# A change to a kernel

A Trainium2 kernel in raw Bass. Each change is traced through the code before it is run; then its result is given, and at the end why.

## The inputs

From the reference program:

~~~python
kernel_name = 'mk_gnn_resnorm_d2_gnn_r8_8ad2d4'
~~~

The reference program's inputs, by name, type and shape:

~~~text
x: float32 [6250, 256]
src: int32 [200000]
dst: int32 [200000]
edge_weight: float32 [200000]
L0_gnn_W: float32 [256, 256]
L1_gnn_Wp: float32 [256, 20]
L1_gnn_bp: float32 [20]
L1_gnn_gp: float32 [20]
L1_gnn_betap: float32 [20]
L1_gnn_Wk: float32 [400, 256]
L1_gnn_bk: float32 [256]
L1_gnn_gk: float32 [256]
L1_gnn_betak: float32 [256]
L1_gnn_We: float32 [512, 1]
L1_gnn_be: float32 [1]
L1_gnn_Wn: float32 [256, 256]
L1_gnn_bn: float32 [256]
L1_gnn_W_ih: float32 [768, 256]
L1_gnn_W_hh: float32 [768, 256]
L1_gnn_b_ih: float32 [768]
L1_gnn_b_hh: float32 [768]
L1_gnn_g_ln: float32 [256]
L1_gnn_beta_ln: float32 [256]
L1_gnn_Wc: float32 [512, 256]
L1_gnn_bc: float32 [256]
L1_gnn_gc: float32 [256]
L1_gnn_betac: float32 [256]
~~~

## The kernel

This version passes the check below. Parts that the changes do not touch are left out, as marked.

~~~python
from contextlib import ExitStack
import concourse.bass as bass
from concourse import mybir
P = 128
D = 256
K = 20
G = 4
GE = G * P
EPS = 1e-5
FAR = 1 << 24
MSG = D + 1
KA = K + 1
ROW = D + 1 + KA + 1
PS0, NA0 = D + 1, ROW - 1
HC = D + 1
# ... lines 16 to 19 left out
SG = 16
# ... lines 21 to 27 left out
AX_X = mybir.AxisListType.X
F32 = mybir.dt.float32
F32R = mybir.dt.float32r
I32 = mybir.dt.int32
U32 = mybir.dt.uint32
U8 = mybir.dt.uint8
ENG = mybir.EngineType
class Chain:
# ... lines 36 to 44 left out
    def loop_ended(self, start, n, per):
        assert self.taken == per, (self.taken, per)
        self.done = start + n * per
def at(a, i, n=1, step=1):
    if isinstance(i, int):
        return a[:, i * step:i * step + n]
    return a[:, bass.ds(i * step, n)]
def is_zero(i):
    return isinstance(i, int) and i == 0
def rows(a, i, n=P):
    return a[i * P:i * P + n, :] if isinstance(i, int) else a[bass.ds(i * P, n), :]
def gnn_program(nc, io, V, E, EP):
    NT = -(-V // P)
    VL = V - (NT - 1) * P
    NB = NT + NT % 2
    ET = E // EP
# ... lines 61 to 66 stand in the diff
    LO = 32
    HI = -(-(NT * P) // (BN * LO))
    BP = HI * LO
    NS = -(-((E + P * NBK) // P) // (SG * UN)) * UN
    TE = NS * SG
    BLK = E // P + 1
    MP = -(-TE // P)
    TM = MP * P
# ... lines 75 to 77 left out
    assert BP == TSR * TSC and RB * RES <= BP and NBK <= RB * RES and TE - SG >= (E + P * NBK) // P
    NA = NT * MSG
    MASKW = -(-NB * ET // 4)
    SPARE = max(MASKW, NA + G * MSG)
    assert E == EP * ET and ET == SL * SC and GP <= P and EP <= P and NB <= P
    with ExitStack() as ctx:
        def sb(name, shape, dt=F32):
            return ctx.enter_context(nc.sbuf_tensor(name, shape, dt))
        def sem(name):
            return ctx.enter_context(nc.semaphore(name))
        erec_dram = nc.dram_tensor("erec_dram", [BLK * P, 2], F32).ap()
        tile_dram = nc.dram_tensor("tile_dram", [TM], I32).ap()
        tilef_dram = nc.dram_tensor("tilef_dram", [2, TM], F32).ap()
        first_dram = nc.dram_tensor("first_dram", [2, BP], F32).ap()
        sums_of_dram = nc.dram_tensor("sums_of_dram", [BP * BN], F32).ap()
        m_dram = nc.dram_tensor("m_dram", [NT * P, KA * HC], F32).ap()
        hist_dram = nc.dram_tensor("hist_dram", [(NS - 1) * QN, 2 * MSG], F32).ap()
        rec_dram = nc.dram_tensor("rec_dram", [E + GE, 4], F32).ap()
        slot_dram = nc.dram_tensor("slot_dram", [EP, ET], F32).ap()
        msg_dram = nc.dram_tensor("msg_dram", [E + GE, MSG], F32).ap()
        tab_dram = nc.dram_tensor("tab_dram", [NT * P, ROW], F32).ap()
# ... lines 99 to 106 stand in the diff
            used = [0]
            def cut(*shape):
                n = 1
                for s in shape:
                    n *= s
                v = arena[:, used[0]:used[0] + n]
                used[0] += n
                if len(shape) == 2:
                    v = v.rearrange("p (a b) -> p a b", a=shape[0])
                if len(shape) == 3:
                    v = v.rearrange("p (a b c) -> p a b c", a=shape[0], b=shape[1])
                return v
            return cut
# ... lines 120 to 129 stand in the diff
        oh_lo, oh_hi = c(2, SC, LO), c(2, SC, HI)
        diag, per_hi, spread = c(4, HI), c(HI), c(HI, LO)
        bcnt, bend, tend, short_b, next_b, tiles_i = [c(BP) for _ in range(6)]
        tjunk = [c(BP) for _ in range(3)]
        tbk, tblock, tnode = [c(MP) for _ in range(3)]
        trow_i = c(MP).bitcast(I32)
        c = cutter(arena_n[:, 2 * NA - 2000:])
# ... lines 137 to 143 stand in the diff
        lo_f, hi_f = scan
        lohi_i = prod[0].bitcast(I32)
        recs = arena_r[0:EP, 0:4 * ET]
        erecs = arena_r[0:EP, 4 * ET:6 * ET]
        falls = erecs[:, 0:ET]
        c = cutter(arena_r)
        src_of, local_of = c(TE).bitcast(I32), c(TE)
        m_row = c(TE)[0:1].bitcast(I32)
        mark = arena_r[:, 3 * TE:]
        c = cutter(mark)
        oh_t = c(2, GE)
        c = cutter(mark)
        block_recs = c(4, P, 2)
        c = cutter(mark)
# ... lines 158 to 164 stand in the diff
        c = cutter(arena_e)
        dst_i, src_i = c(ET)[0:EP].bitcast(I32), c(ET)[0:EP].bitcast(I32)
        w_f, dloc = c(ET)[0:EP], c(ET)[0:EP]
        src_slot = c(ET)[0:EP]
        c = cutter(arena_e)
        next_slot, running = c(NT * P)[0:1], c(4)[0:1]
        some_dst, some_slot = c(ET)[0:1].bitcast(I32), c(ET)[0:1]
        slot_f = arena_e[0:EP, 0:ET]
# ... lines 173 to 180 stand in the diff
        assert KA * HC <= 4 * G * MSG + 4 * NX
        c = cutter(arena_n)
        feat, m_ring = c(UN, SG, ROW), c(SG, HC)
        prods, prods_t = c(2, G * KM), c(2, 4 * P)
        lgm, e1, cm, cb, cx, ex_c = [c(P) for _ in range(6)]
        hrow = arena_n[:, 0:2 * NA]
        c = cutter(arena_e)
        hgb = c(2, SG, MSG + 1)
        ps_k, ps_c = c(MSG), c(MSG)
        c = cutter(arena_e)
        gln_b, bln_b, gc_b, bc_b, ctx_f, wa, wb, ya, yb, outb = [c(D) for _ in range(10)]
        xf, xr = [[c(D) for _ in range(2)] for _ in range(2)]
        cat, tr4, cat_t, rz, bias_r, brz_r, bcr_r = c(2 * D), c(4 * P), c(4 * P), c(2 * D), c(4 * D), c(2 * D), c(D)
# ... lines 194 to 214 stand in the diff
        tix = sb("tix", [P, MP])
        lo_mask, hi_mask = sb("lo_mask", [P, LO]), sb("hi_mask", [P, 4])
        digit_i, digit_f = sb("digit_i", [P, 2], I32), sb("digit_f", [P, 2])
        idxq = sb("idxq", [P, 4, G], I32)
        idxs = sb("idxs", [P, UN, SG], I32)
        sloc_i = sb("sloc_i", [P, G], I32)
        wt_b = sb("wt_b", [1, ROW])
# ... lines 222 to 227 left out
        block_of, node_of = sb("block_of", [P, MP], I32), sb("node_of", [P, MP])
# ... lines 229 to 243 left out
        pool_steps, dve_steps, act_steps = sem("pool_steps"), sem("dve_steps"), sem("act_steps")
# ... lines 245 to 247 left out
        s_map, s_mapst, s_mapld = sem("tile_map_ready"), sem("maps_stored"), sem("tile_map_loaded")
# ... lines 249 to 254 left out
        s_rowld, s_recs = sem("rows_and_left_loaded"), sem("records_loaded")
# ... lines 256 to 259 left out
        m_out = [sem(f"m_scattered{q}") for q in range(4)]
# ... lines 261 to 303 left out
        HEAD = 4
        def last_loop(engine, body, before=None, after=None):
# ... lines 306 to 309 left out
            with engine.Fori(0, pairs) as it:
# ... lines 311 to 315 left out
                after(pairs)
            for t in range(1 + 2 * pairs, NT):
# ... lines 318 to 331 stand in the diff
            return recq[:, u, :].rearrange("p (j f) -> p j f", f=4)
        def over_nodes(a):
            return a.unsqueeze(2).broadcast_to([P, G, P])
        iota_g = iota[:, :].unsqueeze(1).broadcast_to([P, G, P])
        def grouped(a):
            return a.rearrange("p (j n) -> p j n", j=G)
        def past(engine, sem, n):
            if not isinstance(n, int) or n > 0:
                engine.wait_ge(sem, n)
        def own(a):
            return a[:, 0:4 * (GE // 4 + BN)].rearrange("p (s x) -> p s x", s=ST)[:, :, 0:GE // 4].rearrange(
# ... lines 343 to 355 left out
        def earlier(it, main, n):
            g, u, _ = main
# ... lines 358 to 360 left out
        def _(sp):
            sp.dma_start(dst_i, io["dst"].rearrange("(p t) -> p t", p=EP)).then_inc(s_in, 16)
            sp.dma_start(next_i[0:EP - 1, :], io["dst"].rearrange("(p t) -> p t", p=EP)[1:EP, 0:1],
                         allow_slow_non_contiguous=True).then_inc(s_in, 16)
            sp.dma_start(src_i, io["src"].rearrange("(p t) -> p t", p=EP)).then_inc(s_in, 16)
            sp.dma_start(w_f, io["edge_weight"].rearrange("(p t) -> p t", p=EP)).then_inc(s_in, 16)
            def map_edge_tiles():
                sp.wait_ge(s_tmap, 1)
                sp.dma_start(tile_dram.rearrange("(p m) -> p m", p=P), trow_i).then_inc(s_mapst, 16)
                for i, m in enumerate((tbk, tnode)):
                    sp.dma_start(tilef_dram[i].rearrange("(p m) -> p m", p=P), m).then_inc(s_mapst, 16)
                for i, m in enumerate((tjunk[0], tend)):
                    sp.dma_start(first_dram[i:i + 1, :], m[0:1, :]).then_inc(s_mapst, 16)
                sp.wait_ge(s_mapst, 48 + 80)
                with nc.allow_non_contiguous_dma("maps turned"):
                    sp.dma_start(tile_bk[:, 0, :], tilef_dram[1, 0:TE].rearrange("(g i) -> i g", i=SG)).then_inc(s_tmapld, 16)
# ... lines 377 to 380 left out
                sp.wait_ge(s_tmapld, 16 * (BN + 2))
            for k in range(2):
# ... lines 383 to 395 stand in the diff
            sp.dma_start(erec_dram[E:BLK * P, :], no_edge[0:BLK * P - E, :]).then_inc(s_tailst, 16)
            sp.wait_ge(s_sums, 1)
            sp.dma_start(sums_of_dram.rearrange("(p c) -> p c", p=TSR), sums_of.rearrange("p c n -> p (c n)")).then_inc(s_mapst, 16)
            sp.wait_ge(s_mapst, 192)
            sp.dma_start(sums_row[:, 0, :], sums_of_dram[0:NT * P].rearrange("(t p) -> p t", p=P),
                         allow_slow_non_contiguous=True).then_inc(s_tmapld, 16)
            sp.wait_ge(s_packed, 6)
            sp.dma_start(erec_dram[0:E, :].rearrange("(p t) f -> p (t f)", p=EP), erecs).then_inc(s_recst, 16)
            sp.dma_start(rec_dram[0:E, :].rearrange("(p t) f -> p (t f)", p=EP), recs).then_inc(s_recst, 16)
            xv = x_all.rearrange("p (t c) -> p t c", c=MSG)
            sp.dma_start(xv[:, 0:NT - 1, 0:D],
                         io["x"][0:(NT - 1) * P, :].rearrange("(t p) d -> p t d", p=P)).then_inc(s_x, 16)
# ... lines 408 to 437 stand in the diff
                sp.wait_ge(n_ma, 5 * t + 3)
                sp.sem_inc(e_gate, 1)
# ... lines 440 to 450 left out
                sp.dma_start(rows(m_dram, t)[:, low:KA * HC], arena_e[:, low:KA * HC]).then_inc(n_m1, 16)
# ... lines 452 to 464 left out
            with sp.Fori(1, NT - 1) as t:
                store_m(t - 1, t)
            store_m(NT - 2, None)
            store_row(NT - 1)
# ... lines 469 to 474 stand in the diff
                sp.dma_start(hist_dram[bass.ds(g * QN, QN), :], acc[0:QN, u % 2, :]).then_inc(e_hist[u % 2], 16)
            def load_m(it):
                for u in range(UN):
                    _, row_m = nc.values_load_multi_w_load_instructions(
                        m_row[0:1, bass.ds(it * (UN * SG) + u * SG, SG)], engines=[ENG.SP], min_val=0, max_val=KM * (NBK - 1),
                        skip_runtime_bounds_check_because="the buckets are clamped to their number")
                    for s in range(ST):
                        past(sp, e_h, it * (UN * SG) + (u * SG + (s + 1) * G - SG))
                        sp.sem_inc(e_gate, 1)
                        for i in range(s * G, (s + 1) * G):
                            sp.dma_start(m_ring[0:KM, i, :], m_rows[bass.ds(row_m[i], KM), :]).then_inc(e_mld[s], 16)
# ... lines 486 to 488 left out
            with sp.Fori(1, NS // UN) as it:
# ... lines 490 to 499 left out
            for dst, name in ((gln_b, "g_ln"), (bln_b, "beta_ln"), (gc_b, "gc"), (bc_b, "betac")):
                sp.dma_start(dst, io["L1_gnn_" + name].partition_broadcast(P)).then_inc(f_w, 16)
            sp.dma_start(gk_col[:, 0, :], io["L1_gnn_gk"].rearrange("(c p) -> p c", p=P),
                         allow_slow_non_contiguous=True).then_inc(f_w, 16)
# ... lines 504 to 507 left out
            sp.dma_start(bcr_r[0:1, :], io["L1_gnn_bc"].unsqueeze(0)).then_inc(f_w, 16)
# ... lines 509 to 527 left out
        def _(pool):
            step = Chain(pool, pool_steps)
            step(nc.gpsimd.memset(ident[:, :], 0.0))
            step(nc.gpsimd.affine_select(out=ident[:, :], in_=ident[:, :], compare_op=ALU.not_equal, fill=1.0,
                                         base=0, pattern=[[-1, P]], channel_multiplier=1))
            step(nc.gpsimd.memset(before, 1.0))
            step(nc.gpsimd.affine_select(out=before, in_=before, compare_op=ALU.is_gt, fill=0.0,
                                         base=0, pattern=[[1, P]], channel_multiplier=-1))
# ... lines 536 to 541 stand in the diff
            step(nc.gpsimd.memset(minus_half[:, :], -0.5))
            step(nc.gpsimd.memset(eps_c[:, :], EPS))
            step(nc.gpsimd.iota(tix[:, :], [[1, MP]], base=0, channel_multiplier=MP,
                                allow_small_or_imprecise_dtypes=True))
            step(nc.gpsimd.iota(iota_sg[:, :], [[1, NS]], base=0, channel_multiplier=0,
                                allow_small_or_imprecise_dtypes=True))
            step(nc.gpsimd.iota(pcol[:, 0:1], [[1, 1]], base=0, channel_multiplier=1,
                                allow_small_or_imprecise_dtypes=True))
            step(nc.gpsimd.iota(pcol[:, 1:2], [[1, 1]], base=100, channel_multiplier=100,
                                allow_small_or_imprecise_dtypes=True))
            step(nc.gpsimd.iota(node6[:, :], [[BN, TSC]], base=0, channel_multiplier=BN * TSC,
                                allow_small_or_imprecise_dtypes=True))
# ... lines 554 to 556 left out
            step(nc.gpsimd.iota(own_rows(sel[:, :]), [[G, ST], [1, G], [0, BN]], base=0, channel_multiplier=0,
                                allow_small_or_imprecise_dtypes=True))
            step(nc.gpsimd.memset(n_of[:, :], 999.0))
            step(nc.gpsimd.iota(own_rows(n_of[:, :]), [[0, ST], [0, G], [1, BN]], base=0, channel_multiplier=0,
                                allow_small_or_imprecise_dtypes=True))
            step(nc.gpsimd.memset(ones[:, :], 1.0))
            nc.gpsimd.memset(gate[:, :], 0.0).then_inc(s_const, 1)
            pool.sem_inc(m_gate, HEAD)
            def count_and_place():
# ... lines 566 to 588 left out
                with pool.Fori(0, EP) as p:
# ... lines 590 to 599 left out
                    nc.gpsimd.dma_start(slot_dram[bass.ds(p, 1), :], some_slot).then_inc(s_chunkst, 16)
# ... lines 601 to 606 left out
            with pool.If(nc.values_load(moved_i[0:1, 0:1], engines=[ENG.Pool], min_val=0, max_val=E,
                                        skip_runtime_bounds_check_because="a count of edges") > 0):
                count_and_place()
                with pool.Fori(0, SL) as it:
# ... lines 611 to 621 left out
                    for i in range(SC):
                        nc.gpsimd.indirect_dma_start(
                            out=rec_dram, in_=stage[0:EP, 4 * i:4 * i + 4], in_offset=None,
                            out_offset=bass.IndirectOffsetOnAxis(ap=sidx[0:EP, i:i + 1].bitcast(U32), axis=0),
                        ).then_inc(s_scat, 16)
                        nc.gpsimd.indirect_dma_start(
                            out=erec_dram, in_=stage[0:EP, 4 * SC + 2 * i:4 * SC + 2 * i + 2], in_offset=None,
                            out_offset=bass.IndirectOffsetOnAxis(ap=sidx[0:EP, i:i + 1].bitcast(U32), axis=0),
                        ).then_inc(s_scat, 16)
                    pool.wait_ge(s_scat, 32 * SC * (it + 1))
            pool.sem_inc(s_order, 1)
            pool.wait_ge(s_tailst, 48)
            for m in range(MP):
                if m >= 4:
                    pool.wait_ge(s_tturn, m - 3)
                nc.gpsimd.indirect_dma_start(
                    out=block_recs[:, m % 4].rearrange("p e f -> p (e f)"), out_offset=None,
# ... lines 639 to 645 stand in the diff
                    nc.gpsimd.tensor_tensor(gate[:, u:u + 1], ones[:, 0:1], ones[:, 1:2], ALU.mult).then_inc(m_gate, 1)
                    for j in range(G):
                        nc.gpsimd.indirect_dma_start(
                            out=msg_dram, in_=msgs[:, u, j, :], in_offset=None,
                            out_offset=bass.IndirectOffsetOnAxis(ap=idxq[:, u, j:j + 1].bitcast(U32), axis=0),
                            bounds_check=E - 1, oob_is_err=False,
                        ).then_inc(m_out[u], 16)
# ... lines 653 to 687 left out
        def _(act):
# ... lines 689 to 691 left out
            act.dma_start(bk_b[:, :], io[L1 + "bk"].partition_broadcast(P)).then_inc(s_wt, 16)
            act.dma_start(wt_b[:, 0:D], io[L1 + "bn"].unsqueeze(0)).then_inc(s_wt, 16)
            act.dma_start(wt_b[:, D:D + 1], io[L1 + "be"].unsqueeze(0)).then_inc(s_wt, 16)
            act.dma_start(wt_b[:, PS0:PS0 + K], io[L1 + "bp"].unsqueeze(0)).then_inc(s_wt, 16)
            act.dma_start(gk_b[:, :], io[L1 + "gk"].partition_broadcast(P)).then_inc(s_wt, 16)
            for dst, name in ((betak_b, "betak"), (gp_b, "gp"), (betap_b, "betap")):
                act.dma_start(dst[:, :], io[L1 + name].partition_broadcast(P)).then_inc(s_wt, 16)
# ... lines 699 to 704 left out
            with nc.allow_non_contiguous_dma("columns of weights"):
# ... lines 706 to 708 left out
                act.dma_start(wt[:, :, ROW - 1:ROW], io[L1 + "We"][D:2 * D, :].rearrange("(c p) d -> p c d", p=P)).then_inc(s_wt, 16)
# ... lines 710 to 712 left out
            for m in range(MP):
                n = turned_tiles(m)
                act.wait_ge(s_tturn, m + 1)
                nc.scalar.activation(local_of[:, m:TE:MP], ps[:, 4 + m % 2, 0:n], ACT.Copy).then_inc(s_tloc, 1)
            act.sem_inc(m_msg, HEAD)
            def weigh(it):
                for u in range(4):
                    g, q = it * 4 + u, u % 2
                    act.wait_ge(m_oht, nth(g, HEAD))
                    nc.scalar.activation(oh_t[:, q, :], ps[:, q, :], ACT.Copy).then_inc(m_ohts, 1)
                    if not is_zero(it):
                        act.wait_ge(m_out[u], 16 * G * it)
                    for j in range(G):
                        act.wait_ge(m_x, nth(g * 4 + j))
# ... lines 727 to 733 stand in the diff
                if not is_zero(t):
                    act.wait_ge(n_m0 if u < 5 else n_m1, 16 * t)
                nc.scalar.activation(m_st[:, 2 * u:2 * u + 2, 1:HC], ps[:, 4 + u % 4, :].rearrange("p (h d) -> p h d", h=2),
# ... lines 737 to 740 left out
            def sums_rows(t):
                past(act, n_at, t)
                nc.scalar.activation(sums_sb, at(agg_all, t, D, MSG), ACT.Copy).then_inc(n_sums, 1)
# ... lines 744 to 755 left out
            def table_rows(t):
# ... lines 757 to 759 left out
                nc.scalar.activation(row, ps[:, 3, 0:ROW], ACT.Copy).then_inc(n_hv, 1)
# ... lines 761 to 783 left out
            act.wait_ge(a_add, nth(NG - 1, HEAD))
# ... lines 785 to 806 left out
            def copied(q):
# ... lines 808 to 810 left out
                nc.scalar.activation(hgb[:, u % 2, i, 0:HC], ps[:, bank_of(i), 0:HC], ACT.Copy).then_inc(e_hga, 1)
# ... lines 812 to 825 left out
            def context_rows(g):
                act.wait_ge(e_pc, (g + 1) * SG)
                past(act, e_k2, g)
                nc.scalar.activation(ps_c, ps[:, 5, 0:MSG], ACT.Copy).then_inc(e_ps, 1)
            def kron_rows(g):
                act.wait_ge(e_pk, (g + 1) * SG)
                past(act, e_k2, g)
                nc.scalar.activation(ps_k, ps[:, 4, 0:MSG], ACT.Copy).then_inc(e_ps, 1)
# ... lines 834 to 906 left out
        def _(dve):
# ... lines 908 to 910 left out
            tt, ts, stt = nc.vector.tensor_tensor, nc.vector.tensor_scalar, nc.vector.scalar_tensor_tensor
            step(nc.vector.memset(wt_b[:, NA0 - 1:NA0], 1.0))
            nc.vector.memset(wt_b[:, NA0:ROW], 0.0).then_inc(s_wzero, 1)
            dve.wait_ge(s_in, 64)
# ... lines 915 to 921 stand in the diff
                step(ts(digit_i[:, 1:2], digit_i[:, 0:1], LO - 1, None, ALU.bitwise_and))
                step(nc.vector.tensor_copy(digit_f[:, 1:2], digit_i[:, 1:2]))
                step(ts(lo_mask[:, :], iota[:, 0:LO], digit_f[:, 1:2], None, ALU.is_equal))
                step(ts(digit_i[:, 1:2], digit_i[:, 0:1], 5, None, ALU.arith_shift_right))
                step(nc.vector.tensor_copy(digit_f[:, 1:2], digit_i[:, 1:2]))
                step(ts(hi_mask[:, :], iota[:, 0:4], digit_f[:, 1:2], None, ALU.is_equal))
                step(ts(sel[:, :], sel[:, :], pcol[:, 0:1], None, ALU.is_equal))
                step(nc.vector.tensor_copy(bk_f, dst_i))
                step(ts(bk_f, bk_f, (BN - 1) / 2, 1.0 / BN, ALU.subtract, ALU.mult))
                step(ts(bk_f, bk_f, ROUND, ROUND, ALU.add, ALU.subtract))
                step(nc.vector.tensor_copy(bk_i, bk_f))
                step(ts(lohi_i, bk_i, 5, None, ALU.arith_shift_right))
# ... lines 934 to 936 left out
                def digits_of(b, q):
# ... lines 938 to 940 left out
                    tt(oh_hi[0:EP, q], at(hi_f, b, SC, SC).unsqueeze(2).broadcast_to([EP, SC, HI]),
                       iota[0:EP, 0:HI].unsqueeze(1).broadcast_to([EP, SC, HI]), ALU.is_equal).then_inc(s_lo, 1)
# ... lines 943 to 951 left out
                tt(spread, per_hi.unsqueeze(2).broadcast_to([P, HI, LO]),
                   lo_mask[:, :].unsqueeze(1).broadcast_to([P, HI, LO]), ALU.mult).then_inc(s_spread, 1)
            def map_buckets():
                dve.wait_ge(s_bsums, 1)
                tiles = tjunk[2]
# ... lines 957 to 985 left out
                nc.vector.memset(tjunk[0][:, NBK:BP], float(2 * TE)).then_inc(s_tmap, 1)
# ... lines 987 to 990 left out
            def map_slots():
# ... lines 992 to 1007 left out
                tt(sums_of[:, :, :], last_t[:, 1, :].unsqueeze(2).broadcast_to([TSR, TSC, BN]),
                   iota[0:TSR, 0:BN].unsqueeze(1).broadcast_to([TSR, TSC, BN]), ALU.add).then_inc(s_sums, 1)
# ... lines 1010 to 1013 left out
            for k, ids in enumerate((dst_i, src_i)):
                if k == 1:
                    count_buckets()
                    map_buckets()
                    dve.wait_ge(s_mapst, 48 + 80)
                    map_slots()
                step(ts(bk_i, ids, 7, None, ALU.arith_shift_right))
                step(nc.vector.tensor_copy(bk_f, bk_i))
                with dve.Fori(0, NB) as b:
                    ts(at(mask8, b, ET, ET), bk_f, at(iota[0:EP, :], b), 0.0, ALU.is_equal, ALU.add,
                       accum_out=at(cnt[0:EP, :], b)).then_inc(s_counted, 1)
                dve.wait_ge(s_totals, k + 1)
                step(nc.vector.tensor_copy(total[:, 0:NB], ps[:, 4, 0:NB]))
                step(nc.vector.memset(total[:, NB:NB + 1], 0.0))
                step(nc.vector.tensor_tensor_scan(base[:, :], ones[:, 0:NB], total[:, 0:NB], 0.0, ALU.mult, ALU.add))
# ... lines 1029 to 1057 stand in the diff
                for q in range(2):
                    m = at(mask8, it * 2 + q, ET, ET)
                    step(nc.vector.tensor_tensor_scan(scan[q], one_row, m, at(base[0:EP, :], it * 2 + q),
                                                      ALU.mult, ALU.add))
                    dve.wait_ge(s_psum, nth(it * 2 + (q - 2), HEAD))
                    tt(prod[q], scan[q], m, ALU.mult).then_inc(s_prod, 1)
            step.loop_ended(held, NB // 2, 2)
            dve.wait_ge(s_prod, NB)
            dve.wait_ge(s_psum, nth(NB - 1, HEAD))
            step(nc.vector.tensor_copy(src_slot, ps[0:EP, 0:4, :].rearrange("p b c -> p (b c)")[:, 0:ET]))
            nc.vector.memset(x_all[:, (NT - 1) * MSG:NT * MSG], 0.0).then_inc(s_tail, 1)
# ... lines 1069 to 1094 left out
            sign, size = junk[:, 0, 0:D], junk[:, 1, 0:D]
# ... lines 1096 to 1108 left out
            dve.wait_ge(s_rowld, 80)
            def local_nodes(m):
                dve.wait_ge(s_tload[m % 4], 16 * (m // 4 + 1))
                local = block_recs[:, m % 4, :, 1]
                ts(local, local, node_of[:, m:m + 1], None, ALU.subtract).then_inc(s_local, 1)
            def turned_sources(m):
                n = turned_tiles(m)
                dve.wait_ge(s_tturn, m + 1)
                nc.vector.tensor_copy(src_of[:, m:TE:MP], ps[:, 2 + m % 2, 0:n]).then_inc(s_tsrc, 1)
# ... lines 1118 to 1122 left out
            held = step.done
            def prepare_messages(it):
                step.loop(held, it, 28)
                for u in range(4):
                    g, q = it * 4 + u, u % 2
                    if not is_zero(it):
# ... lines 1129 to 1139 stand in the diff
                    step(nc.vector.tensor_copy(idxq[:, u, :], rec(u)[:, :, 3]))
                    step(nc.vector.tensor_copy(sloc_i[:, :], rec(u)[:, :, 0]))
# ... lines 1142 to 1165 stand in the diff
                    mask_pads(g + 1, (u + 1) % 4)
                    dve.wait_ge(a_sum, nth(g - 1, HEAD))
                    onehot(oh[:, 1 - q, 0:GE], msgs[:, (u + 1) % 4, :, D]).then_inc(a_oh, 1)
                    dve.wait_ge(a_sum, nth(g, HEAD))
                    dve.wait_ge(a_add, nth(g - 1, HEAD))
                    tt(at(agg_all, nt[u], D, MSG), at(agg_all, nt[u], D, MSG), ps[:, q, 0:D], ALU.add).then_inc(a_add, 1)
            step.loop_ended(held, NG // 4, 4)
# ... lines 1173 to 1176 left out
            def normalize(out, src, deviation, i):
                dve.wait_ge(deviation, i)
                step(nc.vector.reciprocal(st[:, 9:10], st[:, 8:9]))
                return ts(out, src, st[:, 6:7], st[:, 9:10], ALU.subtract, ALU.mult)
            dve.wait_ge(a_add, nth(NG - 1, HEAD))
# ... lines 1182 to 1186 left out
            def m_part(t, u):
# ... lines 1188 to 1190 left out
                move(m_st[:, 2 * u:2 * u + 2, 1:HC], ps[:, 4 + u % 4, :].rearrange("p (h d) -> p h d", h=2)).then_inc(n_md, 1)
# ... lines 1192 to 1210 left out
            def pj_rows(t, m):
# ... lines 1212 to 1224 left out
                nc.vector.tensor_copy(pj4[:, :, 0:K], pj.unsqueeze(1).broadcast_to([P, 4, K])).then_inc(n_row, 1)
# ... lines 1226 to 1244 left out
            PERN = 9
            node_stage(0, None, None)
            node_stage(1, 0, None)
            held = step.done - PERN
# ... lines 1249 to 1268 left out
            def take_indices(g, u):
                nc.vector.tensor_copy(idxs[:, u, :], every[:, bass.ds(g * SG, SG)]).then_inc(e_idx, 1)
            def onehots(g, u):
                past(dve, e_pk, (g - 3) * SG)
                tt(own(oh[:, u, :]),
                   local_of[:, bass.ds(g * SG, SG)].rearrange("p (s j) -> p s j", s=ST).unsqueeze(3).broadcast_to([P, ST, G, BN]),
                   iota[:, 0:BN].unsqueeze(1).unsqueeze(1).broadcast_to([P, ST, G, BN]), ALU.is_equal).then_inc(e_oh, 1)
            def products(q, it):
# ... lines 1277 to 1281 left out
                tt(prods[:, s % 2, :].rearrange("p (j n a) -> p j n a", j=G, n=BN),
                   feat[:, u, s * G:(s + 1) * G, PS0:PS0 + KA].unsqueeze(2).broadcast_to([P, G, BN, KA]),
                   oh[:, u, s * P:(s + 1) * P].rearrange("p (j y) -> p j y", j=G)[:, :, s * BN:(s + 1) * BN]
                   .unsqueeze(3).broadcast_to([P, G, BN, KA]), ALU.mult).then_inc(e_a, 1)
            def copied(q, j):
# ... lines 1287 to 1291 left out
                nc.vector.tensor_copy(hgb[:, u % 2, i, 0:HC], ps[:, bank_of(i), 0:HC]).then_inc(e_hg, 1)
# ... lines 1293 to 1302 left out
            def row_max(g, u):
                dve.wait_ge(e_t1, g + 1)
                nc.vector.tensor_reduce(mrow[:, u % 2:u % 2 + 1], ps[:, 6, 0:P], AX_X, ALU.min).then_inc(e_mr, 1)
# ... lines 1306 to 1313 left out
            def slot_max(g, u):
# ... lines 1315 to 1319 left out
                tt(dif[0:QN, :], new, mks[0:QN, :], ALU.subtract).then_inc(e_dif, 1)
# ... lines 1321 to 1328 left out
            def add_slots(g, b, rounds):
# ... lines 1330 to 1334 left out
                stt(out=acc[0:QN, b, MSG:2 * MSG], in0=acc[0:QN, 1 - b, MSG:2 * MSG], scalar=fack[0:QN, :],
                    in1=ps[0:QN, 7, P:P + MSG], op0=ALU.mult, op1=ALU.add).then_inc(e_acc, 1)
# ... lines 1337 to 1384 left out
            held = step.done
# ... lines 1386 to 1465 left out
            last_loop(dve, last_stage, enter, lambda n: step.loop_ended(start[0], n, 2 * PER2))
            result(NT - 1, (NT - 1) % 2)
        @block.tensor
        def _(pe):
            mm = nc.tensor.matmul
# ... lines 1471 to 1477 stand in the diff
                pe.wait_ge(s_map, k)
                mm(ps[:, 4, 0:NB], ones[0:EP, :], cnt[0:EP, :], start=True, stop=True)
                mm(ps[0:EP, 5, 0:NB], before[0:EP, 0:EP], cnt[0:EP, :], start=True, stop=True).then_inc(s_totals, 1)
            def count_digits(b, q, first=False, last=False):
                pe.wait_ge(s_lo, b + 1)
                for c in range(4):
                    ins = mm(ps[:, 6, 0:4 * HI], oh_lo[0:EP, q, 4 * c:4 * c + 4, :].rearrange("p c l -> p (c l)"),
# ... lines 1485 to 1490 left out
            with pe.Fori(1, SL // 2 - 1) as it:
# ... lines 1492 to 1503 left out
            mm(ps[:, 7, 0:1], n_of[0:1, :], ones[0:1, 0:1], start=True, stop=True).then_inc(s_bsums, 1)
# ... lines 1505 to 1521 left out
            mm(ps[:, 4, 0:1], ones[0:EP, :], moved[0:EP, :], start=True, stop=True).then_inc(s_moved, 1)
# ... lines 1523 to 1529 left out
            for m in range(MP):
# ... lines 1531 to 1533 left out
                    pe.wait_ge(s_tloc, m - 1)
                turn(ps[:, 2 + m % 2, 0:P], block_recs[:, m % 4, :, 0])
# ... lines 1536 to 1546 stand in the diff
                    for j in range(G):
                        ins = turn(ps[:, q, j * P:(j + 1) * P], oh[:, q, j * P:(j + 1) * P])
                    ins.then_inc(m_oht, 1)
# ... lines 1550 to 1556 stand in the diff
                for u in range(4):
                    g, q = it * 4 + u, u % 2
                    pe.wait_ge(a_oh, nth(g))
                    pe.wait_ge(a_add, nth(g - 2, HEAD))
                    for j in range(G):
                        ins = mm(ps[:, q, 0:D], oh[:, q, j * P:(j + 1) * P], msgs[:, u, j, 0:D],
# ... lines 1563 to 1685 left out
            def sum_slots(g, next_too):
# ... lines 1687 to 1692 left out
                mm(ps[0:QN, 7, P:P + MSG], cx[:, 0:QN], ps_c, start=True, stop=True).then_inc(e_k2, 1)
# ... lines 1694 to 1807 left out
def kernel(**inputs):
# ... lines 1809 to 1818 left out
    V, E = inputs["x"].shape[0], inputs["src"].shape[0]
# ... lines 1820 to 1823 left out
~~~

## The check

Each version is built for the chip and then run in the instruction-level simulator with its race detector on. The run must end, and the outputs must be finite and agree with the reference within bounds. A version can fail by a data race, a semaphore race, a deadlock, NaN or inf, wrong values, a read of memory that it has not written, or a refusal by the build. The simulator fills memory that was never written with NaN and refuses most reads of bytes that still belong to an earlier tile.

## Change 1, to the kernel above

~~~diff
--- before.py
+++ after.py
@@ -61,6 +61,9 @@
     NG = -(-((E + (GE - 1) * NT) // GE) // 4) * 4
     NX = NG + 4
     GP = NX // 4
+    NGM = -(-((E + (P - 1) * NT) // P) // (4 * G)) * 4
+    NCM = -(-(NGM * G) // P)
+    NXM = NCM * P
     SC = 16
     SL = ET // SC
     NBK = -(-V // BN)
@@ -99,8 +102,10 @@
         x1_dram = nc.dram_tensor("x1_dram", [NT * P, D], F32).ap()
         map_dram = nc.dram_tensor("map_dram", [4, NX], I32).ap()
         left_dram = nc.dram_tensor("left_dram", [2, NX], F32).ap()
+        block_map_dram = nc.dram_tensor("block_map_dram", [2, NXM], I32).ap()
+        block_left_dram = nc.dram_tensor("block_left_dram", [1, NXM], F32).ap()
         ps = ctx.enter_context(nc.psum_tensor("ps", [P, 8, 512], F32))
-        arena_n = sb("arena_n", [P, max(2 * NA, SPARE + P + 14 * NB + 1 + 8 * SC)])
+        arena_n = sb("arena_n", [P, max(2 * NA, SPARE + P + (6 + 2 * NCM) * NB + 1 + 8 * SC)])
         arena_r = sb("arena_r", [P, 6 * ET])
         arena_e = sb("arena_e", [P, 6 * ET])
         def cutter(arena):
@@ -120,10 +125,10 @@
         x_all, agg_all = arena_n[:, 0:NA], arena_n[:, NA:2 * NA]
         mask8 = arena_n[0:EP, 0:MASKW].bitcast(U8)
         before = arena_n[:, SPARE:SPARE + P]
-        cmp = arena_n[:, SPARE + P:SPARE + P + 4 * NB].rearrange("p (a b) -> p a b", a=4)
-        weighed = arena_n[:, SPARE + P + 4 * NB:SPARE + P + 8 * NB].rearrange("p (a b) -> p a b", a=4)
+        cmp = arena_n[:, SPARE + P:SPARE + P + NCM * NB].rearrange("p (a b) -> p a b", a=NCM)
+        weighed = arena_n[:, SPARE + P + NCM * NB:SPARE + P + 2 * NCM * NB].rearrange("p (a b) -> p a b", a=NCM)
         tail = agg_all[:, 0:G * MSG]
-        c = cutter(arena_n[:, SPARE + P + 8 * NB:])
+        c = cutter(arena_n[:, SPARE + P + 2 * NCM * NB:])
         stage, sidx_f, sidx = c(6 * SC), c(SC)[0:EP], c(SC).bitcast(I32)
         gsz, gend, short, total, gsz_i = c(NB), c(NB), c(NB), c(NB + 1), c(2, NB).bitcast(I32)
         c = cutter(arena_n[0:P, 0:MASKW])
@@ -137,7 +142,7 @@
         tile_bk, first_sg, last_t = c(2, NS)[0:SG], c(2, RB), c(2, TSC)[0:TSR]
         sums_of, node6, turn6 = c(TSC, BN)[0:TSR], c(TSC)[0:TSR], c(2, TSC)[0:TSR]
         first_i, last_i = c(RB).bitcast(I32), c(TSC)[0:TSR].bitcast(I32)
-        assert SPARE + P + 14 * NB + 1 + 8 * SC <= 2 * NA - 2000 and NA + NX * 16 <= 2 * NA - 2000
+        assert SPARE + P + (6 + 2 * NCM) * NB + 1 + 8 * SC <= 2 * NA - 2000 and NA + NGM * 16 + 2 * NXM <= 2 * NA - 2000
         c = cutter(arena_r)
         bk_i, bk_f = c(ET)[0:EP].bitcast(I32), c(ET)[0:EP]
         scan, prod = [c(ET)[0:EP] for _ in range(2)], [c(ET)[0:EP] for _ in range(2)]
@@ -158,7 +163,11 @@
         acc = c(2, 2 * MSG)
         sums_sb = mark[:, 0:D]
         assert 3 * TE + 4 * MSG <= 6 * ET
-        rec_all = agg_all[:, 0:NX * 16]
+        rec_all = agg_all[:, 0:NGM * 16]
+        block_left = agg_all[:, NGM * 16:NGM * 16 + NXM]
+        block_tile = agg_all[0:1, NGM * 16 + NXM:NGM * 16 + 2 * NXM].bitcast(I32)
+        assert NXM <= TE
+        block_row = m_row[:, 0:NXM]
         c = cutter(arena_r)
         raw_w, wih_t, wc = c(12, D), c(2 * 3 * D), c(4, D)
         whh_t = c(2 * 3 * D)
@@ -173,8 +182,7 @@
         assert NT * P + 4 + 2 * ET <= 6 * ET
         c = cutter(arena_e)
         msgs = c(4, G, MSG)
-        row_of = c(2, NX)[0:1].bitcast(I32)
-        left = c(2, NX)
+        row_of, left, _ = c(NX)[0:1].bitcast(I32), c(NX), c(2 * NX)
         w0_t, wt, tr2, row, wk = c(2 * D), c(2, ROW), c(2, D), c(ROW), c(3, 2, D)
         c = cutter(arena_e)
         m_st = c(KA, HC)
@@ -194,21 +202,22 @@
         ident = sb("ident", [P, P])
         ones = sb("ones", [P, P])
         iota = sb("iota", [P, P])
-        gidx = sb("gidx", [P, 4])
+        gidx, gidx_m = sb("gidx", [P, 4]), sb("gidx_m", [P, NCM])
         minus_half = sb("minus_half", [P, 1])
         eps_c = sb("eps_c", [P, 1])
         gate = sb("gate", [P, 6])
         cnt, base = sb("cnt", [P, NB]), sb("base", [P, NB])
-        tmap_f = sb("tmap_f", [P, 4])
-        tmap_i = sb("tmap_i", [P, 4, 4], I32)
-        left_f = sb("left_f", [P, 2, 4])
+        tmap_f = sb("tmap_f", [P, NCM])
+        tmap_i, tmap_m = sb("tmap_i", [P, 2, 4], I32), sb("tmap_m", [P, 2, NCM], I32)
+        left_f, left_m = sb("left_f", [P, 4]), sb("left_m", [P, NCM])
+        slot_end = sb("slot_end", [P, 1])
         slot128 = sb("slot128", [P, G])
         moved = sb("moved", [P, 1])
         next_i = sb("next_i", [P, 1], I32)
         falls_over = sb("falls_over", [P, 1])
         moved_i = sb("moved_i", [1, 1], I32)
         far = sb("far", [P, G])
-        tile_of = sb("tile_of", [1, 2, NX], I32)
+        tile_of = sb("tile_of", [1, NX], I32)
         recq = sb("recq", [P, 4, 16])
         oh = sb("oh", [P, 4, GE + 32])
         ohx = sb("ohx", [P, 2, GE + 32])
@@ -318,14 +327,14 @@
                 body(t, t % 2)
         def is_tile(t):
             return not isinstance(t, int) or 0 <= t < NT
-        def tiles_of(engine, order, g, n):
+        def tiles_of(engine, tiles, g, n):
             _, v = nc.values_load_multi_w_load_instructions(
-                tile_of[0:1, order, bass.ds(g, n)], engines=[engine], min_val=0, max_val=NT - 1,
+                tiles[0:1, bass.ds(g, n)], engines=[engine], min_val=0, max_val=NT - 1,
                 skip_runtime_bounds_check_because="the map is clamped to the last tile")
             return v
-        def first_rows(order, g, n):
+        def first_rows(firsts, g, n):
             _, v = nc.values_load_multi_w_load_instructions(
-                row_of[0:1, order, bass.ds(g, n)], engines=[ENG.SP], min_val=0, max_val=E,
+                firsts[0:1, bass.ds(g, n)], engines=[ENG.SP], min_val=0, max_val=E,
                 skip_runtime_bounds_check_because="the rows are clamped to the edges' number")
             return v
         def rec(u):
@@ -383,13 +392,20 @@
                 if k == 1:
                     map_edge_tiles()
                 sp.wait_ge(s_map, k + 1)
+                if k == 0:
+                    for i in range(2):
+                        sp.dma_start(block_map_dram[i].rearrange("(c p) -> p c", c=NCM), tmap_m[:, i, :],
+                                     allow_slow_non_contiguous=True).then_inc(s_mapst, 16)
+                    sp.dma_start(block_left_dram[0].rearrange("(c p) -> p c", c=NCM), left_m[:, :],
+                                 allow_slow_non_contiguous=True).then_inc(s_mapst, 16)
+                    continue
                 for i in range(2):
-                    sp.dma_start(map_dram[2 * k + i].rearrange("(c p) -> p c", c=4), tmap_i[0:GP, 2 * k + i, :],
+                    sp.dma_start(map_dram[i].rearrange("(c p) -> p c", c=4), tmap_i[0:GP, i, :],
                                  allow_slow_non_contiguous=True).then_inc(s_mapst, 16)
-                sp.dma_start(left_dram[k].rearrange("(c p) -> p c", c=4), left_f[0:GP, k, :],
+                sp.dma_start(left_dram[0].rearrange("(c p) -> p c", c=4), left_f[0:GP, :],
                              allow_slow_non_contiguous=True).then_inc(s_mapst, 16)
-                sp.wait_ge(s_mapst, 48 + 128 * k)
-                sp.dma_start(tile_of[0:1, k, :], map_dram[2 * k:2 * k + 1, :]).then_inc(s_mapld, 16)
+                sp.wait_ge(s_mapst, 176)
+                sp.dma_start(tile_of[:, :], map_dram[0:1, :]).then_inc(s_mapld, 16)
             sp.wait_ge(s_tail, 2)
             sp.dma_start(rec_dram[E:E + GE, :].rearrange("(p j) c -> p (j c)", p=P), tail[:, 0:G * 4]).then_inc(s_tailst, 16)
             sp.dma_start(msg_dram[E:E + GE, :].rearrange("(p j) c -> p (j c)", p=P), tail).then_inc(s_tailst, 16)
@@ -408,30 +424,31 @@
             sp.dma_start(xv[0:VL, NT - 1, 0:D], io["x"][(NT - 1) * P:V, :]).then_inc(s_x, 16)
             sp.wait_ge(s_order, 1)
             sp.wait_ge(s_tailst, 48)
-            sp.dma_start(m_row, tile_dram[0:TE].unsqueeze(0)).then_inc(s_rowld, 16)
-            for k in range(2):
-                sp.dma_start(row_of[:, k, :], map_dram[2 * k + 1:2 * k + 2, :]).then_inc(s_rowld, 16)
-                sp.dma_start(left[:, k, :], left_dram[k].partition_broadcast(P)).then_inc(s_rowld, 16)
+            sp.dma_start(block_row, block_map_dram[1:2, :]).then_inc(s_rowld, 16)
+            sp.dma_start(block_tile, block_map_dram[0:1, :]).then_inc(s_rowld, 16)
+            sp.dma_start(block_left, block_left_dram[0].partition_broadcast(P)).then_inc(s_rowld, 16)
+            sp.dma_start(row_of, map_dram[1:2, :]).then_inc(s_rowld, 16)
+            sp.dma_start(left, left_dram[0].partition_broadcast(P)).then_inc(s_rowld, 16)
             sp.wait_ge(s_rowld, 80)
             sp.sem_inc(s_recs, HEAD)
-            with sp.Fori(0, GP) as it:
-                start = first_rows(0, it * 4, 4)
+            with sp.Fori(0, NGM) as it:
+                start = first_rows(block_row, it * G, G)
                 sp.wait_ge(s_recs, 64 * it + HEAD)
-                for u in range(4):
-                    sp.dma_start(at(rec_all, it * 4 + u, 16, 16),
-                                 rec_dram[bass.ds(start[u], GE), :].rearrange("(p j) f -> p (j f)", p=P)
-                                 ).then_inc(s_recs, 16)
+                for j in range(G):
+                    sp.dma_start(at(rec_all, it * G + j, 4, 4),
+                                 rec_dram[bass.ds(start[j], P), :]).then_inc(s_recs, 16)
             for u in range(4):
-                sp.wait_ge(m_out[u], 16 * G * (NG // 4))
+                sp.wait_ge(m_out[u], 16 * G * (NGM // 4))
+            sp.dma_start(m_row, tile_dram[0:TE].unsqueeze(0)).then_inc(s_rowld, 16)
             def load_messages(g, start, u):
                 sp.wait_ge(a_sum, nth(g - 4, HEAD))
                 sp.dma_start(msgs[:, u].rearrange("p j c -> p (j c)"),
                              msg_dram[bass.ds(start, GE), :].rearrange("(p j) c -> p (j c)", p=P)).then_inc(a_in[u], 16)
             with sp.Fori(0, NG // 4) as it:
-                start = first_rows(1, it * 4, 4)
+                start = first_rows(row_of, it * 4, 4)
                 for u in range(4):
                     load_messages(it * 4 + u, start[u], u)
-            load_messages(NG, first_rows(1, NG, 1)[0], 0)
+            load_messages(NG, first_rows(row_of, NG, 1)[0], 0)
             m_rows = m_dram.rearrange("n (a c) -> (n a) c", c=HC)
             low = 10 * HC
             def store_m(t, node):
@@ -469,6 +486,7 @@
             store_m(NT - 1, None)
             sp.wait_ge(n_m0, 16 * NT)
             sp.wait_ge(n_m1, 16 * NT)
+            sp.wait_ge(s_rowld, 96)
             def store_sums(g, u):
                 sp.wait_ge(e_acc, g + 1)
                 sp.sem_inc(e_gate, 1)
@@ -536,6 +554,10 @@
             step(nc.gpsimd.iota(iota[:, :], [[1, P]], base=0, channel_multiplier=0,
                                 allow_small_or_imprecise_dtypes=True))
             step(nc.gpsimd.iota(gidx[0:GP, :], [[GP, 4]], base=0, channel_multiplier=1,
+                                allow_small_or_imprecise_dtypes=True))
+            step(nc.gpsimd.iota(gidx_m[:, :], [[P, NCM]], base=0, channel_multiplier=1,
+                                allow_small_or_imprecise_dtypes=True))
+            step(nc.gpsimd.iota(slot_end[:, :], [[1, 1]], base=P, channel_multiplier=P,
                                 allow_small_or_imprecise_dtypes=True))
             step(nc.gpsimd.iota(slot128[:, :], [[P, G]], base=P, channel_multiplier=G * P,
                                 allow_small_or_imprecise_dtypes=True))
@@ -639,7 +661,7 @@
                     in_=erec_dram.rearrange("(b e) f -> b (e f)", e=P),
                     in_offset=bass.IndirectOffsetOnAxis(ap=block_of[:, m:m + 1].bitcast(U32), axis=0),
                 ).then_inc(s_tload[m % 4], 16)
-            with pool.Fori(0, NG // 4) as it:
+            with pool.Fori(0, NGM // 4) as it:
                 for u in range(4):
                     pool.wait_ge(m_loc, nth(it * 4 + u))
                     pool.wait_ge(m_msg, nth((it * 4 + u) * 4 + 3, HEAD))
@@ -727,7 +749,7 @@
                         nc.scalar.activation(msgs[:, u, j, 0:D], ps[:, 2 + j, 0:D], ACT.Copy,
                                              scale=recq[:, u, 4 * j + 2:4 * j + 3]).then_inc(m_msg, 1)
             weigh(0)
-            with act.Fori(1, NG // 4) as it:
+            with act.Fori(1, NGM // 4) as it:
                 weigh(it)
             def m_part(t, u):
                 act.wait_ge(n_m, 10 * t + (u + 1))
@@ -915,7 +937,7 @@
             step(ts(bk_i, dst_i, P - 1, None, ALU.bitwise_and))
             step(nc.vector.tensor_copy(dloc, bk_i))
             dve.wait_ge(s_const, 1)
-            dve.wait_ge(pool_steps, 21)
+            dve.wait_ge(pool_steps, 23)
             def count_buckets():
                 step(nc.vector.tensor_copy(digit_f[:, 0:1], pcol[:, 0:1]))
                 step(nc.vector.tensor_copy(digit_i[:, 0:1], digit_f[:, 0:1]))
@@ -1029,29 +1051,33 @@
                 step(tt(base[:, :], base[:, :], total[:, 0:NB], ALU.subtract))
                 step(stt(out=base[0:EP, :], in0=base[0:EP, :], scalar=-1.0, in1=ps[0:EP, 5, 0:NB],
                          op0=ALU.add, op1=ALU.add))
-                step(ts(gsz_i[:, 0, :], total[:, 0:NB], float(GE - 1), None, ALU.add))
-                step(ts(gsz_i[:, 1, :], gsz_i[:, 0, :], GE.bit_length() - 1, None, ALU.arith_shift_right))
+                size, n, cols = (P, P, NCM) if k == 0 else (GE, GP, 4)
+                group_no, tiles_k, left_k = (gidx_m, tmap_m, left_m) if k == 0 else (gidx, tmap_i, left_f)
+                cmp_k, weighed_k, sum_k = cmp[0:n, 0:cols], weighed[0:n, 0:cols], tmap_f[0:n, 0:cols]
+                step(ts(gsz_i[:, 0, :], total[:, 0:NB], float(size - 1), None, ALU.add))
+                step(ts(gsz_i[:, 1, :], gsz_i[:, 0, :], size.bit_length() - 1, None, ALU.arith_shift_right))
                 step(nc.vector.tensor_copy(gsz, gsz_i[:, 1, :]))
                 step(nc.vector.tensor_tensor_scan(gend, ones[:, 0:NB], gsz, 0.0, ALU.mult, ALU.add))
-                step(tt(cmp[0:GP], gend[0:GP, :].unsqueeze(1).broadcast_to([GP, 4, NB]),
-                        gidx[0:GP, :].unsqueeze(2).broadcast_to([GP, 4, NB]), ALU.is_le))
-                step(nc.vector.tensor_reduce(tmap_f[0:GP, :], cmp[0:GP], AX_X, ALU.add))
-                step(ts(tmap_i[0:GP, 2 * k, :], tmap_f[0:GP, :], float(NT - 1), None, ALU.min))
+                step(tt(cmp_k, gend[0:n, :].unsqueeze(1).broadcast_to([n, cols, NB]),
+                        group_no[0:n, :].unsqueeze(2).broadcast_to([n, cols, NB]), ALU.is_le))
+                step(nc.vector.tensor_reduce(sum_k, cmp_k, AX_X, ALU.add))
+                step(ts(tiles_k[0:n, 0, :], sum_k, float(NT - 1), None, ALU.min))
                 def over_buckets(a):
-                    return a.unsqueeze(1).broadcast_to([GP, 4, NB])
-                step(stt(out=short, in0=gsz, scalar=-float(GE), in1=total[:, 0:NB],
+                    return a.unsqueeze(1).broadcast_to([n, cols, NB])
+                step(stt(out=short, in0=gsz, scalar=-float(size), in1=total[:, 0:NB],
                          op0=ALU.mult, op1=ALU.add))
-                step(tt(weighed[0:GP], cmp[0:GP], over_buckets(short[0:GP, :]), ALU.mult))
-                step(nc.vector.tensor_reduce(tmap_f[0:GP, :], weighed[0:GP], AX_X, ALU.add))
-                step(stt(out=tmap_f[0:GP, :], in0=gidx[0:GP, :], scalar=float(GE), in1=tmap_f[0:GP, :],
+                step(tt(weighed_k, cmp_k, over_buckets(short[0:n, :]), ALU.mult))
+                step(nc.vector.tensor_reduce(sum_k, weighed_k, AX_X, ALU.add))
+                step(stt(out=sum_k, in0=group_no[0:n, :], scalar=float(size), in1=sum_k,
                          op0=ALU.mult, op1=ALU.add))
-                step(ts(tmap_f[0:GP, :], tmap_f[0:GP, :], float(E), None, ALU.min))
-                step(nc.vector.tensor_copy(tmap_i[0:GP, 2 * k + 1, :], tmap_f[0:GP, :]))
-                step(tt(weighed[0:GP], cmp[0:GP], over_buckets(total[0:GP, 1:NB + 1]), ALU.mult))
-                step(nc.vector.tensor_reduce(left_f[0:GP, k, :], weighed[0:GP], AX_X, ALU.add))
-                step(ts(left_f[0:GP, k, :], left_f[0:GP, k, :], total[0:GP, 0:1], None, ALU.add))
-                step(tt(left_f[0:GP, k, :], left_f[0:GP, k, :], tmap_f[0:GP, :], ALU.subtract))
-                ts(left_f[0:GP, k, :], left_f[0:GP, k, :], float(P), None, ALU.mult).then_inc(s_map, 1)
+                step(ts(sum_k, sum_k, float(E), None, ALU.min))
+                step(nc.vector.tensor_copy(tiles_k[0:n, 1, :], sum_k))
+                step(tt(weighed_k, cmp_k, over_buckets(total[0:n, 1:NB + 1]), ALU.mult))
+                left_k = left_k[0:n, :]
+                step(nc.vector.tensor_reduce(left_k, weighed_k, AX_X, ALU.add))
+                step(ts(left_k, left_k, total[0:n, 0:1], None, ALU.add))
+                step(tt(left_k, left_k, sum_k, ALU.subtract))
+                ts(left_k, left_k, float(-P if k == 0 else P), None, ALU.mult).then_inc(s_map, 1)
             held = step.done
             with dve.Fori(0, NB // 2) as it:
                 step.loop(held, it, 2)
@@ -1129,11 +1155,11 @@
                         dve.wait_ge(m_out[u], 16 * G * it)
                     dve.wait_ge(m_gate, nth(g - 4, HEAD))
                     dve.wait_ge(m_oht, nth(g - 2, HEAD))
-                    dve.wait_ge(s_recs, 64 * (it + 1) + HEAD)
+                    dve.wait_ge(s_recs, 64 * (it * 4 + (u + 1)) + HEAD)
                     step(move(recq[:, u, :], at(rec_all, g, 16, 16)))
                     local, there = rec(u)[:, :, 1], rec(u)[:, :, 3]
-                    step(stt(out=local, in0=slot128[:, :], scalar=at(left[:, 0, :], g), in1=local,
-                             op0=ALU.subtract, op1=ALU.max))
+                    step(stt(out=local, in0=at(block_left, g, G, G), scalar=slot_end[:, :], in1=local,
+                             op0=ALU.add, op1=ALU.max))
                     step(ts(far[:, :], local, float(P), float(FAR), ALU.is_ge, ALU.mult))
                     step(tt(there, there, far[:, :], ALU.max))
                     onehot(oh[:, q, 0:GE], rec(u)[:, :, 1]).then_inc(m_oh, 1)
@@ -1142,24 +1168,24 @@
                     step(ts(sloc_i[:, :], sloc_i[:, :], P - 1, None, ALU.bitwise_and))
                     nc.vector.tensor_copy(msgs[:, u, :, D], sloc_i[:, :]).then_inc(m_loc, 1)
             prepare_messages(0)
-            with dve.Fori(1, NG // 4) as it:
+            with dve.Fori(1, NGM // 4) as it:
                 prepare_messages(it)
-            step.loop_ended(held, NG // 4, 28)
-            dve.wait_ge(s_recs, 64 * GP + HEAD)
+            step.loop_ended(held, NGM // 4, 28)
+            dve.wait_ge(s_recs, 64 * NGM + HEAD)
             step(nc.vector.memset(agg_all, 0.0))
             dve.wait_ge(a_in[0], 16)
             def mask_pads(g, u):
                 local = msgs[:, u, :, D]
-                step(stt(out=local, in0=slot128[:, :], scalar=at(left[:, 1, :], g), in1=local,
+                step(stt(out=local, in0=slot128[:, :], scalar=at(left, g), in1=local,
                          op0=ALU.subtract, op1=ALU.max))
             mask_pads(0, 0)
             onehot(oh[:, 0, 0:GE], msgs[:, 0, :, D]).then_inc(a_oh, 1)
             held = step.done
-            dve.wait_ge(s_mapld, 32)
+            dve.wait_ge(s_mapld, 16)
             dve.sem_inc(a_add, HEAD)
             with dve.Fori(0, NG // 4) as it:
                 step.loop(held, it, 4)
-                nt = tiles_of(ENG.DVE, 1, it * 4, 4)
+                nt = tiles_of(ENG.DVE, tile_of, it * 4, 4)
                 for u in range(4):
                     g, q = it * 4 + u, u % 2
                     dve.wait_ge(a_in[(u + 1) % 4], 16 * (it + 1 + (u == 3)))
@@ -1471,7 +1497,7 @@
             def turn(out, src):
                 return nc.tensor.transpose(out, src, ident[:, :])
             pe.wait_ge(s_const, 1)
-            pe.wait_ge(pool_steps, 21)
+            pe.wait_ge(pool_steps, 23)
             pe.sem_inc(s_psum, HEAD)
             def total_buckets(k):
                 pe.wait_ge(s_counted, NB * (k + 1))
@@ -1536,11 +1562,11 @@
                 turn(ps[:, 4 + m % 2, 0:P], block_recs[:, m % 4, :, 1]).then_inc(s_tturn, 1)
             pe.wait_ge(s_tsrc, MP)
             pe.wait_ge(s_tloc, MP)
-            pe.wait_ge(s_mapld, 32)
+            pe.wait_ge(s_rowld, 80)
             pe.wait_ge(s_x, 32)
             pe.sem_inc(m_oht, HEAD)
-            with pe.Fori(0, NG // 4) as it:
-                nt = tiles_of(ENG.PE, 0, it * 4, 4)
+            with pe.Fori(0, NGM // 4) as it:
+                nt = tiles_of(ENG.PE, block_tile, it * (4 * G), 4 * G)
                 for u in range(4):
                     g, q = it * 4 + u, u % 2
                     pe.wait_ge(m_oh, nth(g))
@@ -1550,7 +1576,7 @@
                     pe.wait_ge(m_ohts, nth(g))
                     for j in range(G):
                         pe.wait_ge(m_msg, nth((g - 1) * 4 + j, HEAD))
-                        mm(ps[:, 2 + j, 0:D], oh_t[:, q, j * P:(j + 1) * P], at(x_all, nt[u], D, MSG),
+                        mm(ps[:, 2 + j, 0:D], oh_t[:, q, j * P:(j + 1) * P], at(x_all, nt[u * G + j], D, MSG),
                            start=True, stop=True).then_inc(m_x, 1)
             pe.sem_inc(a_sum, HEAD)
             with pe.Fori(0, NG // 4) as it:
~~~

### Trace

1. The hunks in order.
   - Sizes: NGM (groups of four 128-edge blocks), NCM and NXM are added.
   - DRAM: block_map_dram and block_left_dram are added.
   - arena_n: cmp and weighed get NCM columns; the assert changes. rec_all takes NGM*16 columns; block_left and block_tile lie behind it in agg_all; block_row aliases m_row.
   - arena_e: row_of and left shrink inside the same 4*NX columns.
   - New small tensors: gidx_m, tmap_m, left_m, slot_end. tile_of becomes [1, NX].
   - SP: map stores, the `continue` for k=0, new row loads, one record DMA per block, m_row loaded later, a wait for s_rowld 96.
   - Pool: two iotas and the loop length. ACT: the loop length.
   - DVE: map arithmetic by `size, n, cols`, the s_recs wait, the pad mask, s_mapld 16.
   - PE: s_rowld 80 replaces s_mapld 32; 16 tile numbers per trip.

2. Do the sizes fit the asserts? `KA * HC <= 4 * G * MSG + 4 * NX` reads 5397 <= 4112 + 4*NX, so NX is at least 322 and E is around 140000 or more. NCM is then about 9 or more, so `cmp[0:n, 0:4]` for k=1 stays inside. For a trial E=160000, NT=40: blocks = 165080//128 = 1289, NGM = 324, NCM = 11, NXM = 1408. The new term is 5184 + 2816 + 2000 = 10000 against NA = 10280. It fits, narrowly. TE is about E/128 + V/6, near 2100, above NXM. SBUF growth is a few hundred bytes, more than paid back by tile_of.

3. Map arithmetic for k=0. total comes from `ones[0:EP, :]` as stationary operand, so all 128 partitions hold it and n=P is covered. Block c*128+p has number gidx_m[p,c]; cmp counts the buckets that ended earlier. The start is 128*block plus the summed short, clamped to E. left is the cumulative end minus the start, times -P. For a block past all edges, start=E and left=0. total[NB] is memset to 0. The values follow correctly. size.bit_length()-1 is 7 for 128 and 9 for 512.

4. Does the pad mask match the new record layout? The DMA puts edge start+p on partition p, columns 4*(4*it+j). recq takes 16 columns at 16*g, which is four blocks. local becomes max(local, 128+128p-128*left), at least 128 exactly when p >= left. far then sends the scatter out of bounds, as bounds_check=E-1 expects. The one-hot is zero there. G columns of block_left at g*G match the same blocks. The last row read is E+127, inside the stored E+GE tail.

5. s_mapst. k=0 issues three stores (48), with no wait now; map_edge_tiles adds 80 and waits 128. All the increments issued by then sum to exactly 128, so no subset satisfies the wait. k=1 stores wait on s_map 2, then 176, then sums bring 192. Could DVE overwrite a source of the k=0 stores? k=1 writes tmap_i and left_f, while the stores read tmap_m and left_m. Separate tensors close it; tmap_f is never a DMA source.

6. s_recs. SP adds 64 per trip and waits 64*it+4 before the next, so only one trip is in flight. DVE group 0 waits 68; group 1, 132; the last, g=NGM-1, waits 64*NGM+4, which equals SP's total. SP has NGM trips, matching 4*(NGM//4). NGM is a multiple of 4.

7. m_out: Pool makes NGM//4 trips of 64 per u; SP waits 16*G*(NGM//4). ACT, PE, DVE and Pool all use NGM//4. Chain steps per u: move, stt, far, there, idxq, two on sloc_i, which is 7, so 28 per trip.

8. Who else touches block_left and block_tile bytes when they load? They sit at NA+NGM*16 onward. mask8 and the cmp, gsz and total cuts may overlap them. Map use ends before s_map 2, which SP has waited for. The masks feed packing, and s_packed 6 precedes. stage belongs to the Pool move, and SP waits s_order. tail is stored under s_tailst 48. The maps at 2*NA-2000 are kept apart by the assert. The DVE lines between are left out, but the start of this region formerly took rec_all DMAs after the same gates.

9. Does `memset(agg_all, 0.0)` hit block_tile while PE still loads registers from it? In the last trip, with u=3, DVE has waited `m_oht, nth(g - 2, HEAD)`, which is group u=1 of that trip. PE issues those transposes after its 16 loads. So every register read precedes the memset. block_left is read only by stepped DVE instructions, and s_recs plus s_rowld cover the DMA writes.

10. block_row over m_row. SP reads block_row only in its own record loop. The new m_row DMA is issued after that loop and after all the m_out waits. `sp.wait_ge(s_rowld, 96)` stands before load_m. The waits for 80 on SP, PE and DVE can be met only by the first five loads: SP holds the sixth until the messages finish, which needs both PE and DVE past 80. m_row lies at 2*TE to 3*TE, outside `mark`, so oh_t and sums_sb leave it alone.

11. PE gate: block_tile is covered by s_rowld 80. SP reaches that through s_order and s_tailst, neither needing the message loop, so no cycle is visible. tile_of has a single load now, and DVE's s_mapld 16 matches it. Another wait on s_mapld 32 could hide in left-out lines; none is printed.

12. pool_steps: two stepped iotas are inserted, 21 to 23 on DVE and PE. slot_end and gidx_m are therefore written before DVE uses them.

13. Operands and registers. x_all per block uses nt[u*G+j], u*4+j up to 15, in range. PE holds 16 loaded values; SP already loads SG=16 at a time. The register limit is not stated by the Trainium skill. The stt has [P,4] inputs and a [P,1] scalar, all SBUF fp32, from partition 0. Map DMAs have matching I32 or F32 dtypes and few descriptors, far under the 65,535 per engine that the Trainium skill's DMA page allows.

14. Weighing: no fault was met. The riskiest new access is block_tile inside agg_all against the DVE memset, closed by `dve.wait_ge(m_oht, nth(g - 2, HEAD))` in the last trip. Residual risk lies in the narrow arena assert and PE registers. The forecast is a pass.

Verdict before the run: it passes the check (chance of passing: 86 in 100).

### Result

The version passed the check. It also gave the right result on a Trainium2 chip.

## Why change 1 passed

A near version failed with a data race:

~~~text
RaceCondition: Single-core race (core 0)
READ(arena_e) without proper synchronization with prior op WRITE(arena_e) which is DVE instruction #5658, but this READ is only synchronized with DVE instructions through #5656.
Prior Instruction I-5351 : DVE TensorCopy wait:S[dve_steps]>=3558 out=[dt.float32@arena_e_set+5141:[[9600, 128], [1, 256]]] in=[dt.float32@bk_b_set:[[256, 128], [1, 256]]]  update:S[dve_steps]++1
[cut]
~~~

From that version to this one:

~~~diff
--- before.py
+++ after.py
@@ -183,10 +183,9 @@
         c = cutter(arena_e)
         msgs = c(4, G, MSG)
-        row_of = c(NX)[0:1].bitcast(I32)
-        left = c(NX)
+        row_of, left, _ = c(NX)[0:1].bitcast(I32), c(NX), c(2 * NX)
         w0_t, wt, tr2, row, wk = c(2 * D), c(2, ROW), c(2, D), c(ROW), c(3, 2, D)
         c = cutter(arena_e)
         m_st = c(KA, HC)
-        assert KA * HC <= 4 * G * MSG + 2 * NX + 2 * D + 2 * ROW + 2 * D
+        assert KA * HC <= 4 * G * MSG + 4 * NX
         c = cutter(arena_n)
         feat, m_ring = c(UN, SG, ROW), c(SG, HC)
~~~

The layout of `arena_e` could break most easily. `msgs` takes 4*4*257 = 4112 columns. `m_st` starts at column 0 and takes KA*HC = 21*257 = 5397, so it runs past `msgs`. The weight buffers `w0_t`, `wt`, `tr2` follow. The change needs only two NX-wide buffers, but `row_of, left, _ = c(NX)[0:1].bitcast(I32), c(NX), c(2 * NX)` keeps the third cut as padding. `w0_t` therefore starts at 4112 + 4*NX, and `assert KA * HC <= 4 * G * MSG + 4 * NX` puts that at or beyond column 5397.

The near version dropped the padding and relaxed the assert to reach past `w0_t`, `wt` and `tr2`, so its weights began at 4112 + 2*NX. The message gives 9600 columns, so ET = 1600; with EP and NB at most 128, NX is at most 532 and `w0_t` starts by 5176, inside `m_st`. The blamed write of `bk_b` covers 5141 to 5396. That is 20*257 + 1 onward: the last slab of `m_st`, without its first column. The read is cut from the message; likely it takes a weight in those shared bytes, with no wait for DVE #5658. The deciding rule comes from the code: buffers alive together need disjoint bytes, so on the same partitions disjoint columns. Here they have them, so that read needs no such wait. The pass on the chip agrees.

The trace in hindsight. The forecast was right. Step 1 records the decisive fact, `inside the same 4*NX columns`, and step 2 quotes the assert, but uses it only to size NX; no step asks whether `m_st` meets the weights. The named riskiest access, block_tile, is another one. Step 2 claims more than its assert gives in `E is around 140000 or more`: NX, a multiple of 4, is at least 324, giving only E >= 162304 - 511*NT, about 96900 at NT = 128; there NCM is 7, against `about 9 or more`. It stays above 4, so the conclusion holds. E = 160000 was a guess. Steps 8 and 11 rested partly on left-out lines. The result settles the doubts over the arena assert, the PE registers and a hidden s_mapld wait.

To carry over. When a change shrinks buffers cut from a shared arena, recompute the start of every later cut and compare it with the other layouts of that arena that are alive at the same time, here `m_st` against the weights.
